# A change to a kernel

A Trainium2 kernel in raw Bass. Each change is traced through the code before it is run; then its result is given, and at the end why.

## The inputs

The reference program's inputs, by name, type and shape:

~~~text
L0_attn_x: float32 [1, 2048, 128]
L0_attn_w_qkv: float32 [128, 384]
L0_attn_w_proj: float32 [128, 128]
L0_ffn_w_gate: float32 [352, 128]
L0_ffn_w_up: float32 [352, 128]
L0_ffn_w_down: float32 [128, 352]
L1_attn_Wq: float32 [128, 128]
L1_attn_Wk: float32 [128, 128]
L1_attn_Wv: float32 [128, 128]
L1_attn_Wo: float32 [128, 128]
L1_ffn_Wqkv: float32 [6, 128, 3072]
L1_ffn_q_scale: float32 [6, 64]
L1_ffn_k_scale: float32 [6, 64]
L1_ffn_Wo: float32 [6, 1024, 128]
L1_ffn_ln_g: float32 [6, 128]
L1_ffn_ln_b: float32 [6, 128]
L1_ffn_W1: float32 [6, 128, 682]
L1_ffn_b1: float32 [6, 682]
L1_ffn_W2: float32 [6, 341, 128]
L1_ffn_b2: float32 [6, 128]
~~~

## The kernel

This version passes the check below. Parts that the changes do not touch are left out, as marked.

~~~python
from collections import namedtuple
from contextlib import ExitStack
import concourse.bass as bass
from concourse import mybir
F32 = mybir.dt.float32
BF16 = mybir.dt.bfloat16
ALU = mybir.AluOpType
ACT = mybir.ActivationFunctionType
AX = mybir.AxisListType
P = 128
N = 2048
NT = N // P
CH = 512
NC = N // CH
TC = CH // P
H = 16
EPS = 1e-5
HD = P // H
G = 4
NG = H // G
VW = HD + 1
TERMS = [(0, 0), (0, 1), (0, 2), (1, 0), (1, 1), (2, 0)]
# ... lines 23 to 28 stand in the diff
        e.wait_ge(s.ln_v, 1)
        e.tensor_scalar(t.stat[:, 16:16 + n], t.stat[:, 0:n], -1.0 / P, None, ALU.mult).then_inc(s.ln_v, 1)
        e.wait_ge(s.ln_v, 2)
        e.tensor_tensor(xn, x, t.stat[:, 16:16 + n].unsqueeze(2).to_broadcast([P, n, P]), ALU.add).then_inc(s.ln_v, 1)
        e.wait_ge(s.ln_a, 1)
        e.tensor_reduce(t.stat[:, 0:n], sq, AX.X, ALU.add).then_inc(s.ln_v, 1)
        e.wait_ge(s.ln_v, 4)
        e.tensor_scalar(t.stat[:, 16:16 + n], t.stat[:, 0:n], 1.0 / P, EPS, ALU.mult, ALU.add).then_inc(s.ln_v, 1)
        e.wait_ge(s.ln_a, 2)
        e.reciprocal(t.stat[:, 0:n], t.stat[:, 32:32 + n]).then_inc(s.ln_v, 1)
        e.wait_ge(s.ln_v, 6)
        e.tensor_tensor(xn, xn, t.stat[:, 0:n].unsqueeze(2).to_broadcast([P, n, P]), ALU.mult).then_inc(s.ln_v, 1)
    def scalar(e):
        e.wait_ge(s.ln_v, 3)
        e.activation(sq, xn, ACT.Square).then_inc(s.ln_a, 1)
        e.wait_ge(s.ln_v, 5)
        e.activation(t.stat[:, 32:32 + n], t.stat[:, 16:16 + n], ACT.Sqrt).then_inc(s.ln_a, 1)
    return vector, scalar
class Names:
    pass
def semaphores(ctx, nc, prefix, names):
    return namedtuple("Semaphores", names)(*[ctx.enter_context(nc.semaphore(prefix + name)) for name in names.split()])
PIECES = [(0, 0), (0, 1), (1, 0), (0, 2), (1, 1), (1, 2)]
RESTS = [(0, 0), (0, 1), (1, 0), (1, 1)]
def attention_inputs(nc, t, prefix, d, wq_dram, wo_dram, out_by_in):
    with ExitStack() as ctx:
        s = semaphores(ctx, nc, prefix, "ln_v ln_a load xT xT_a xT_b wT wprep proj rot turned rest piece v v_set store")
        xn = ctx.enter_context(nc.sbuf_tensor(prefix + "xn", [P, NT, P], F32))
        sq = ctx.enter_context(nc.sbuf_tensor(prefix + "sq", [P, NT, P], F32))
        xT = ctx.enter_context(nc.sbuf_tensor(prefix + "xT", [P, N], F32))
        cos = ctx.enter_context(nc.sbuf_tensor(prefix + "cos", [P, N], F32))
        sin = ctx.enter_context(nc.sbuf_tensor(prefix + "sin", [P, N], F32))
        rot = ctx.enter_context(nc.sbuf_tensor(prefix + "rot", [P, 2, 2, N], F32))
        piece = ctx.enter_context(nc.sbuf_tensor(prefix + "piece", [P, 6, N], BF16))
        wraw = ctx.enter_context(nc.sbuf_tensor(prefix + "wraw", [P, 4, P], F32))
        wall = ctx.enter_context(nc.sbuf_tensor(prefix + "wall", [P, 3, P], F32))
        wrot = ctx.enter_context(nc.sbuf_tensor(prefix + "wrot", [P, 2, P], F32))
        ps = t.ps
        ln_vector, ln_scalar = layer_norm(nc, t, t.x[:, :, :], xn[:, :, :], sq[:, :, :], s, NT)
        with nc.Block() as block:
            @block.sync
            def _(e):
                for i, w in enumerate(wq_dram):
                    e.dma_start(wraw[:, i, :], w).then_inc(s.load, 16)
                e.dma_start(wraw[:, 3, :], wo_dram).then_inc(s.load, 16)
                e.dma_start(cos[:, :], d.rope_cos).then_inc(s.load, 16)
                e.dma_start(sin[:, :], d.rope_sin).then_inc(s.load, 16)
                for n, (i, j) in enumerate(PIECES):
                    e.wait_ge(s.piece, n + 1)
                    e.dma_start(d.pieces[i, j], piece[:, 3 * i + j, :]).then_inc(s.store, 16)
                e.wait_ge(s.store, 96)
            @block.tensor
            def _(e):
                if out_by_in:
                    e.wait_ge(s.load, 96)
                    for i in range(4):
                        e.transpose(ps[:, 4, i * P:(i + 1) * P], wraw[:, i, :], t.ident[:, :]).then_inc(s.wT, 1)
                e.wait_ge(s.ln_v, 7)
                for i in range(NT):
                    e.transpose(ps[:, i // TC, (i % TC) * P:(i % TC + 1) * P], xn[:, i, :], t.ident[:, :]).then_inc(s.xT, 1)
                e.wait_ge(s.xT_a, 1)
                e.wait_ge(s.xT_b, 1)
                e.wait_ge(s.wprep, 5)
                for i in range(2):
                    if i:
                        e.wait_ge(s.rot, 1)
                    for c in range(NC):
                        e.matmul(ps[:, c, :], wall[:, i, :], xT[:, c * CH:(c + 1) * CH], start=True, stop=True)\
                            .then_inc(s.proj, 1)
                    if i:
                        e.wait_ge(s.rot, 2)
                    for c in range(NC):
                        e.matmul(ps[:, 4 + c, :], wrot[:, i, :], xT[:, c * CH:(c + 1) * CH], start=True, stop=True)\
                            .then_inc(s.proj, 1)
                e.wait_ge(s.rot, 3)
                for i in range(NT):
                    e.matmul(ps[:, i // TC, (i % TC) * P:(i % TC + 1) * P], xT[:, i * P:(i + 1) * P], wall[:, 2, :],
                             start=True, stop=True).then_inc(s.v, 1)
            @block.vector
            def _(e):
# ... lines 109 to 123 left out
                e.wait_ge(s.xT, 8)
                e.tensor_copy(xT[:, 0:N // 2], ps[:, 0:2, :].rearrange("p b n -> p (b n)")).then_inc(s.xT_a, 1)
                def products(i):
                    for b, table in ((0, cos), (1, sin)):
                        e.wait_ge(s.proj, 8 * i + 4 * b + 4)
                        e.tensor_tensor(rot[:, i, b, :], ps[:, 4 * b:4 * b + 4, :].rearrange("p b n -> p (b n)"), table[:, :],
                                        ALU.mult).then_inc(s.rot, 1)
                def add(i):
                    e.wait_ge(s.rot, 2 * i + 2)
                    e.tensor_tensor(rot[:, i, 0, :], rot[:, i, 0, :], rot[:, i, 1, :], ALU.add).then_inc(s.turned, 1)
                def take_off(i, j):
                    e.wait_ge(s.piece, PIECES.index((i, j)) + 1)
                    e.tensor_tensor(rot[:, i, 0, :], rot[:, i, 0, :], piece[:, 3 * i + j, :], ALU.subtract).then_inc(s.rest, 1)
                products(0)
                add(0)
                products(1)
                take_off(0, 0)
                add(1)
                for i, j in RESTS[1:]:
                    take_off(i, j)
            @block.scalar
            def _(e):
                ln_scalar(e)
                e.wait_ge(s.xT, NT)
                e.copy(xT[:, N // 2:N], ps[:, 2:4, :].rearrange("p b n -> p (b n)")).then_inc(s.xT_b, 1)
                for i, j in PIECES:
                    if j:
                        e.wait_ge(s.rest, RESTS.index((i, j - 1)) + 1)
                    else:
                        e.wait_ge(s.turned, i + 1)
                    e.copy(piece[:, 3 * i + j, :], rot[:, i, 0, :]).then_inc(s.piece, 1)
                e.wait_ge(s.v, NT)
                e.wait_ge(s.v_set, 1)
                for b in range(NC):
                    e.copy(t.V[:, TC * b:TC * b + TC, 0:H * VW].rearrange("p t (h w) -> p t h w", w=VW)[:, :, :, 0:HD],
                           ps[:, b, :].rearrange("p (t h d) -> p t h d", t=TC, d=HD)).then_inc(s.xT_b, 1)
            @block.gpsimd
            def _(e):
                e.memset(t.V[:, :, :], 1.0).then_inc(s.v_set, 1)
FI = 352
KT = -(-FI // P)
KL = FI - (KT - 1) * P
QB = 16
SCALE_MIN = 1e-12
WN = 2 * KT * P + FI
FN = TC * FI
CLAMP = 1.0
HALVES = 1.5 * 2.0 ** 22
SPLIT = 2.0 ** 22 + 1.0
BELOW = 1.0 - 2.0 ** -24
QUANT_OPS = 11
LOG_EXP = "natural_log_exp_and_others"
TANH_EXP = "exp_and_others"
def linker(e):
    counts = {}
    def link(ins, sem):
        counts[sem] = counts.get(sem, 0) + 1
        ins.then_inc(sem, 1)
        e.wait_ge(sem, counts[sem])
    return link
def attentions(nc, t, a, d):
    units = [(A, c, g) for A in range(2) for c in range(NC) for g in range(NG)]
    NU = len(units)
    tiles_of = lambda u: TC * (units[u][1] + 1) if units[u][0] else NT
    blocks_of = lambda u: units[u][1] + 1 if units[u][0] else KB
    chunk_of = lambda u: NC * units[u][0] + units[u][1]
    def max_blocks(u):
        A, c, g = units[u]
        out = []
        for qt in range(TC):
            for i in range(G // 2):
                for b in range(blocks_of(u)):
                    for odd in range(2):
                        last = A == 1 and b == c
                        out.append((qt, 2 * i + odd, b, P * (qt + 1) if last else CH, last))
        return out
    first_step = [0]
    for u in range(NU):
        first_step.append(first_step[-1] + tiles_of(u))
    STEPS = first_step[-1]
# ... lines 204 to 212 stand in the diff
        completes[until - 1] = u
    def quarter(step, i):
        blocks = plan[step]
        if i % 2 == 0:
            return []
        return blocks[len(blocks) * (i // 2) // 2:len(blocks) * (i // 2 + 1) // 2]
    unit_of_chunk = lambda C: C * NG
    base = [first_step[unit_of_chunk(c + 1)] for c in range(NC)]
    stretch = lambda c, r: r if c < NC - 1 else r * 9 // 8
    step_of = lambda c, r: base[c] + stretch(c, r)
    W_TOP, W_TURN, W_OUT = 3, 20, 21
    SQUARE, SUM_SQ, ROOT = 5, 6, 7
    TOP_X, TURN_X, TOP_H, DOWN = 10, 16, 27, 45
    GATES = (18, 20, 22, 24)
    TURN_H = (42, 43)
    SQUARE_1, SUM_SQ_1, ROOT_1 = 47, 48, 49
    TURN_Y, MAKE_Q, MAKE_K, MAKE_V = 52, 54, 55, 57
    EARLY = {c: max(first_step[unit_of_chunk(NC + c + 1)] + 4, step_of(NC - 1, 66)) + 16 * (c == 1) for c in range(NC - 1)}
    EARLY_SQUARE, EARLY_SUM, EARLY_ROOT, EARLY_TURN = 3, 4, 5, 8
    SETTLED = step_of(NC - 1, 62)
    turn_table = {W_TURN: [("w", 0, 0)], W_OUT: [("w", 0, 1)]}
    for c in range(NC):
        for r, turn in [(TURN_X, ("x", c, 0)), (TURN_Y, ("y", c, 0)), (MAKE_Q, ("qk", c, 0)), (MAKE_K, ("qk", c, 1)),
                        (MAKE_V, ("v", c, 0))] + [(r, ("gate", c, i)) for i, r in enumerate(GATES)] \
                + [(r, ("h", c, i)) for i, r in enumerate(TURN_H)]:
            turn_table.setdefault(step_of(c, r), []).append(turn)
    for c in range(NC - 1):
        turn_table.setdefault(EARLY[c] + EARLY_TURN, []).append(("z", c, 0))
    turns_at = lambda n: turn_table.get(n, [])
    place, pair_of, before, newest = {}, {}, {}, {}
    for n in range(STEPS):
        for p, use in [(0, ("exp", n, 0)), (1, ("exp", n, 1))] + [(i % 2, x) for i, x in enumerate(turns_at(n))]:
            place[use], pair_of[use], before[use] = len(place), p, newest.get(p)
            newest[p] = place[use]
    with ExitStack() as ctx:
        s = semaphores(ctx, nc, "a_", "stack_k0 stack_k1 stack_q0 stack_q1 stack_q2 stack_q3 scored reduced nmax split "
                       "mrow_even mrow_odd st_ready exp_done pv_done os_done onorm rcp oT clear w_load a_load tab stored "
                       "stack1_0 stack1_1 stack1_2 stack1_3 ones1 ln_v ln_p ln_a q_v q_p up_p f_add rot_p wrot "
                       "base w_tab table shifted prepared")
        stack_k = [s.stack_k0, s.stack_k1]
        stack_q = [s.stack_q0, s.stack_q1, s.stack_q2, s.stack_q3]
        stack_1 = [s.stack1_0, s.stack1_1, s.stack1_2, s.stack1_3]
        mrow_stored = [s.mrow_even, s.mrow_odd]
        sb = lambda name, shape, dt=F32: ctx.enter_context(nc.sbuf_tensor("a_" + name, shape, dt))
        QS = sb("QS", [P, NC, H // 2, CH], BF16)
        KS = [t.stack, sb("KS1", [P, H // 2, N], BF16)]
        V = [t.V, sb("V1", [P, NT, H * VW + 32 - VW])]
        wo = [t.wo, sb("wo1", [P, P])]
        Pb = sb("Pb", [P, 2, G, CH])
        OS = sb("OS", [P, 2, CH])
        part = sb("part", [P, 2, G * TC, KB])
        nmax = sb("nmax", [P, 2, G * TC])
        mrow = sb("mrow", [G * TC, 2, 2, P], BF16)
        rcp = sb("rcp", [P, 2, TC * G])
        o_tok = sb("o_tok", [P, TC, P])
        oT = sb("oT", [P, CH])
        w = sb("w", [P, WN])
        wT = sb("wT", [P, 2, KT * P])
        dT = sb("dT", [P, KT, P])
        wraw = sb("wraw", [P, 4, P])
        wall = sb("wall", [P, 3, P])
        wrot = sb("wrot", [P, 2, P])
        xc = sb("xc", [P, TC, P])
        xn = sb("xn", [P, TC, P])
        work = t.early
        tanh = sb("tanh", [P, FI])
        gate_up = sb("gate_up", [P, 2, FI])
        stat = sb("stat", [P, 5, TC])
        top, scale, inverse = sb("top", [P, FN // QB]), sb("scale", [P, FN // QB]), sb("inverse", [P, FN // QB])
        ps = t.ps
        scratch = [work[:, i * FN:(i + 1) * FN] for i in range(3)]
        hidden = work[:, 3 * FN:4 * FN]
        straight = work[:, 0:2 * CH].rearrange("p (i n) -> p i n", i=2)
        crossed = work[:, 2 * CH:4 * CH].rearrange("p (i n) -> p i n", i=2)
        tab = work[:, 4 * CH:6 * CH].rearrange("p (i n) -> p i n", i=2)
        piece = work[:, 6 * CH:9 * CH].bitcast(BF16).rearrange("p (j i n) -> p j i n", j=3, i=2)
        hT = t.X[:, 0:TC * KT * P].rearrange("p (i n) -> p i n", i=TC)
        xT = t.X[:, TC * KT * P:TC * KT * P + CH]
        flat = lambda ap: ap.rearrange("p b n -> p (b n)")
        rows = lambda k: P if k < KT - 1 else KL
        chunk_at = lambda m: m // 2 if m < 2 * NC else m - 2 * NC
        x_chunk = lambda c: t.x[:, TC * c:TC * (c + 1), :]
        O = ps[:, 6, :]
        RING = [4, 5, 7]
        column = lambda h, qt: (h % 2) * (2 * TC) + (h // 2) * TC + qt
        class Slots:
            def __init__(self):
                self.taken = 0
                self.ends = {}
            def take(self):
                self.taken += 1
                return self.taken - 1
        with nc.Block() as block:
            @block.sync
            def _(e):
                paired = lambda x: x.rearrange("(h p d) n -> p d h n", p=2, d=HD)
                def stack_keys(k, pairs):
                    for odd in range(2):
                        for j in range(len(TERMS)):
                            at = 64 * odd + HD * j
                            e.dma_start(KS[0][at:at + HD, pairs, :], paired(d.pieces[1, TERMS[j][1]])[odd][:, pairs, :])\
                                .then_inc(stack_k[k], 16)
                        at = 64 * odd + MROW
                        e.dma_start(KS[0][at:at + 2, pairs, :], d.ones[:, pairs, :]).then_inc(stack_k[k], 16)
                def stack_queries(c, signal):
                    for odd in range(2):
                        for j in range(len(TERMS)):
                            at = 64 * odd + HD * j
                            e.dma_start(QS[at:at + HD, c, :, :],
                                        paired(d.pieces[0, TERMS[j][0]])[odd][:, :, c * CH:(c + 1) * CH])\
                                .then_inc(signal, 16)
                def load_weights():
                    e.wait_ge(s.clear, 1)
                    for i, name in enumerate(("L0_ffn_w_gate", "L0_ffn_w_up")):
                        v = w[:, i * KT * P:(i + 1) * KT * P].rearrange("p (k n) -> p k n", n=P)
                        e.dma_start(v[:, 0:KT - 1, :], a[name][0:(KT - 1) * P, :].rearrange("(k p) n -> p k n", p=P))\
                            .then_inc(s.w_load, 16)
                        e.dma_start(v[0:KL, KT - 1, :], a[name][(KT - 1) * P:FI, :]).then_inc(s.w_load, 16)
                    e.dma_start(w[:, 2 * KT * P:WN], a["L0_ffn_w_down"]).then_inc(s.w_load, 16)
                    for i, name in enumerate(("L1_attn_Wq", "L1_attn_Wk", "L1_attn_Wv", "L1_attn_Wo")):
                        e.dma_start(wraw[:, i, :], a[name]).then_inc(s.a_load, 16)
                    for odd in range(2):
                        at = 64 * odd + MROW
                        e.dma_start(KS[1][at:at + 2, :, :], d.ones).then_inc(s.ones1, 16)
                def load_tables(c):
                    e.wait_ge(s.q_p, QUANT_OPS * (2 * c + 3))
                    for i, table in enumerate((d.rope_cos, d.rope_sin)):
                        e.dma_start(tab[:, i, :], table[:, c * CH:(c + 1) * CH]).then_inc(s.tab, 16)
                def stack_chunk(c):
                    cols = slice(c * CH, (c + 1) * CH)
                    e.wait_ge(s.rot_p, 8 * (c + 1))
                    for j in range(3):
                        e.dma_start(d.pieces[:, j, :, cols].rearrange("i p n -> p i n"), piece[:, j, :, :])\
                            .then_inc(s.stored, 16)
                    e.wait_ge(s.stored, 48 * (c + 1))
                    for odd in range(2):
                        for j in range(len(TERMS)):
                            at = 64 * odd + HD * j
                            e.dma_start(KS[1][at:at + HD, :, cols], paired(d.pieces[1, TERMS[j][1]])[odd][:, :, cols])\
                                .then_inc(stack_1[c], 16)
                    stack_queries(c, stack_1[c])
                def load_layer(after):
                    e.wait_ge(s.pv_done, first_step[NU // 2])
                    e.dma_start(t.base, a["c_base"]).then_inc(s.base, 16)
                    e.wait_ge(s.stored, 48 * NC)
                    e.dma_start(t.w_qkv, a["L1_ffn_Wqkv"][0]).then_inc(s.base, 16)
                    e.dma_start(t.const, a["c_const"]).then_inc(s.base, 16)
                    for i, name in enumerate(("L1_ffn_q_scale", "L1_ffn_k_scale")):
                        v = a[name][0].rearrange("(o d) -> o d", o=1)
                        e.dma_start(t.scales[:, 2 * i, :], v.partition_broadcast(P)).then_inc(s.w_tab, 16)
                        e.dma_start(t.scales[:, 2 * i + 1, 0:ROT], v[:, ROT:LD].partition_broadcast(P)).then_inc(s.w_tab, 16)
                        e.dma_start(t.scales[:, 2 * i + 1, ROT:LD], v[:, 0:ROT].partition_broadcast(P)).then_inc(s.w_tab, 16)
                stack_keys(0, slice(0, 2))
                stack_queries(0, stack_q[0])
                stack_keys(1, slice(2, H // 2))
# ... lines 368 to 375 stand in the diff
                        for odd in range(2):
                            at = 64 * odd + MROW + j
                            e.dma_start(QS[at:at + 1, c, 2 * g:2 * g + 2, :].rearrange("p h n -> p (h n)"),
                                        mrow[2 * TC * odd:2 * TC * (odd + 1), u % 2, j, :]).then_inc(mrow_stored[u % 2], 16)
                    if u in tables_after:
                        load_tables(tables_after[u])
                    if u in stack_after:
                        stack_chunk(stack_after[u])
                        if stack_after[u] == NC - 1:
                            load_layer(u)
                e.wait_ge(s.base, 48)
            @block.gpsimd
            def _(e):
                link = linker(e)
                blocks = lambda ap: ap.rearrange("p (b k) -> p b k", k=QB)
                def quantize(k, out, src, n):
                    wide = lambda ap: ap[:, 0:n // QB].unsqueeze(2).to_broadcast([P, n // QB, QB])
                    ratio, near, far = [x[:, 0:n] for x in scratch]
                    e.wait_ge(s.q_v, 3 * (k + 1))
                    link(e.tensor_scalar(inverse[:, 0:n // QB], inverse[:, 0:n // QB], BELOW, None, ALU.mult), s.q_p)
                    link(e.tensor_tensor(blocks(ratio), blocks(src), wide(inverse), ALU.mult), s.q_p)
                    link(e.tensor_scalar(near, ratio, CLAMP, -CLAMP, ALU.min, ALU.max), s.q_p)
                    link(e.tensor_scalar(near, near, HALVES, HALVES, ALU.add, ALU.subtract), s.q_p)
                    link(e.tensor_scalar(far, ratio, SPLIT, None, ALU.mult), s.q_p)
                    link(e.tensor_tensor(ratio, far, ratio, ALU.subtract), s.q_p)
                    link(e.tensor_tensor(far, far, ratio, ALU.subtract), s.q_p)
                    link(e.tensor_scalar(ratio, far, CLAMP, -CLAMP, ALU.min, ALU.max), s.q_p)
                    link(e.tensor_tensor(far, far, ratio, ALU.subtract), s.q_p)
                    link(e.tensor_tensor(far, far, near, ALU.add), s.q_p)
                    link(e.tensor_tensor(blocks(out), blocks(far), wide(scale), ALU.mult), s.q_p)
                def centre(m):
                    e.wait_ge(s.ln_v, 4 * m + 2)
                    e.tensor_tensor(xc[:, :, :], x_chunk(chunk_at(m)), stat[:, 1, :].unsqueeze(2).to_broadcast([P, TC, P]),
                                    ALU.add).then_inc(s.ln_p, 1)
                def normalise(m):
                    e.wait_ge(s.ln_a, 3 * m + 3)
                    e.wait_ge(s.ln_p, 2 * m + 1)
                    e.tensor_tensor(xn[:, :, :], xc[:, :, :], stat[:, 4, :].unsqueeze(2).to_broadcast([P, TC, P]), ALU.mult)\
                        .then_inc(s.ln_p, 1)
                    e.wait_ge(s.ln_p, 2 * m + 2)
                def gated(c, i):
                    e.wait_ge(s.exp_done, place["gate", c, i] + 1)
                    link(e.tensor_scalar(tanh[:, :], tanh[:, :], 1.0, 0.5, ALU.add, ALU.mult), s.up_p)
                    link(e.tensor_tensor(tanh[:, :], tanh[:, :], gate_up[:, 0, :], ALU.mult), s.up_p)
                    link(e.tensor_tensor(hidden[:, i * FI:(i + 1) * FI], tanh[:, :], gate_up[:, 1, :], ALU.mult), s.up_p)
                def rotate(c):
                    table = lambda i: tab[:, i, :].unsqueeze(1).to_broadcast([P, 2, CH])
                    e.wait_ge(s.exp_done, place["qk", c, 1] + 1)
                    e.wait_ge(s.tab, 32 * (c + 1))
                    link(e.tensor_tensor(straight, straight, table(0), ALU.mult), s.rot_p)
                    link(e.tensor_tensor(crossed, crossed, table(1), ALU.mult), s.rot_p)
                    link(e.tensor_tensor(straight, straight, crossed, ALU.add), s.rot_p)
                    link(e.tensor_copy(piece[:, 0, :, :], straight), s.rot_p)
                    link(e.tensor_tensor(straight, straight, piece[:, 0, :, :], ALU.subtract), s.rot_p)
                    link(e.tensor_copy(piece[:, 1, :, :], straight), s.rot_p)
                    link(e.tensor_tensor(straight, straight, piece[:, 1, :, :], ALU.subtract), s.rot_p)
                    link(e.tensor_copy(piece[:, 2, :, :], straight), s.rot_p)
                def tables():
                    e.wait_ge(s.base, 48)
                    e.wait_ge(s.w_tab, 96)
                    for i in range(4):
                        e.tensor_tensor(t.tab[:, i, :, :], t.base[:, i, :, :],
                                        t.scales[:, i, :].unsqueeze(1).to_broadcast([P, NT, LD]), ALU.mult).then_inc(s.table, 1)
                e.memset(w[:, :], 0.0).then_inc(s.clear, 1)
                e.memset(V[1][:, :, :], 1.0).then_inc(s.clear, 1)
                quantize(0, w[:, :], w[:, :], WN)
                e.wait_ge(s.exp_done, place["w", 0, 1] + 1)
                pair = lambda ap: ap.rearrange("p i (n two) -> p i n two", two=2)
                e.tensor_scalar(pair(wrot[:, :, :])[:, :, :, 0], pair(wall[:, 0:2, :])[:, :, :, 1], -1.0, None,
                                ALU.mult).then_inc(s.wrot, 1)
                e.tensor_copy(pair(wrot[:, :, :])[:, :, :, 1], pair(wall[:, 0:2, :])[:, :, :, 0]).then_inc(s.wrot, 1)
                for c in range(NC):
                    centre(2 * c)
                    normalise(2 * c)
                    if c:
                        e.wait_ge(s.stored, 48 * c)
                    quantize(2 * c + 1, flat(xn[:, :, :]), flat(xn[:, :, :]), CH)
                    for i in range(TC):
                        gated(c, i)
                    quantize(2 * c + 2, hidden, hidden, FN)
# ... lines 456 to 467 left out
            def _(e):
# ... lines 469 to 511 left out
                def chunk_columns(C):
                    e.wait_ge(s.onorm, NG * (C + 1))
# ... lines 514 to 527 left out
                def values(u, kt, half):
                    A, c, g = units[u]
                    n = first_step[u] + kt
# ... lines 531 to 539 left out
                    for h in range(G):
                        at = VW * (G * g + h)
                        mm = e.matmul(O[32 * h:32 * h + 32, lo:hi], V[A][:, kt, at:at + 32], Pb[:, n % 2, h, lo:hi],
# ... lines 543 to 545 left out
                def turn_weights(bank, i):
# ... lines 547 to 552 left out
                    else:
                        for k in range(KT):
                            at = 2 * KT * P + k * P
                            e.transpose(ps[0:rows(k), bank, k * P:(k + 1) * P], w[:, at:at + rows(k)], t.ident[:, :])
# ... lines 557 to 578 left out
                def turn_hidden(bank, c, j):
                    e.wait_ge(s.q_p, QUANT_OPS * (2 * c + 3))
                    for i in range(2):
                        for k in range(KT):
                            at = (2 * j + i) * FI + k * P
                            tr = e.transpose(ps[0:rows(k), bank + i, k * P:(k + 1) * P], hidden[:, at:at + rows(k)],
# ... lines 585 to 604 left out
                def beside(n):
# ... lines 606 to 624 left out
                    for c in range(NC):
                        if n == step_of(c, DOWN):
                            down(c)
                for k, x in enumerate(max_blocks(0)):
# ... lines 629 to 632 left out
                for u, (A, c, g) in enumerate(units):
# ... lines 634 to 637 left out
                    for kt in range(tiles_of(u)):
                        n = first_step[u] + kt
# ... lines 640 to 661 left out
                        if n - 1 in completes:
                            max_rows(completes[n - 1])
# ... lines 664 to 672 left out
                out_rows(NU - 1)
# ... lines 674 to 677 left out
            def _(e):
# ... lines 679 to 726 left out
                def beside(n):
# ... lines 728 to 746 left out
                    for c in range(NC):
                        if n == step_of(c, SQUARE):
                            square(2 * c)
                        if n == step_of(c, ROOT):
                            inverse_root(2 * c)
                        if n == step_of(c, SQUARE_1):
                            square(2 * c + 1)
                        if n == step_of(c, ROOT_1):
# ... lines 755 to 759 left out
                for u, (A, c, g) in enumerate(units):
                    for kt in range(tiles_of(u)):
                        n = first_step[u] + kt
# ... lines 763 to 770 left out
                    e.wait_ge(s.pv_done, first_step[u + 1])
# ... lines 772 to 779 left out
            def _(e):
# ... lines 781 to 851 left out
                def beside(n):
# ... lines 853 to 855 left out
                    for c in range(NC):
                        if n == step_of(c, SUM_SQ):
                            variance(2 * c)
                        if n == step_of(c, TOP_X):
                            e.wait_ge(s.ln_p, 2 * (2 * c) + 2)
                            tops(2 * c + 1, flat(xn[:, :, :]), CH)
                        if n == step_of(c, TOP_H):
                            e.wait_ge(s.up_p, 3 * TC * (c + 1))
                            tops(2 * c + 2, hidden, FN)
                        if n == step_of(c, DOWN):
                            down(c)
                            mean(2 * c + 1)
                        if n == step_of(c, SUM_SQ_1):
# ... lines 869 to 873 left out
                for k, x in enumerate(max_blocks(0)):
# ... lines 875 to 879 left out
                for u, (A, c, g) in enumerate(units):
                    C = chunk_of(u)
                    for kt in range(tiles_of(u)):
                        n = first_step[u] + kt
                        for v, k, x in plan[n]:
                            reduce_block(v, k, *x)
                        if n - 1 in completes:
                            max_rows(completes[n - 1])
                        if n in completes:
                            unit_maxima(completes[n])
# ... lines 890 to 898 left out
                out_rows(NU - 1)
# ... lines 900 to 905 left out
LD = 64
LH = 16
HALF = LH // 2
INNER = LH * LD
# ... lines 910 to 933 left out
def layers(nc, t, a):
    with ExitStack() as ctx:
# ... lines 936 to 981 left out
        with nc.Block() as block:
# ... lines 983 to 1084 left out
            def _(e):
# ... lines 1086 to 1090 left out
                def project(l, T, i, b):
# ... lines 1092 to 1100 left out
                    at = i * INNER + b * CH
                    e.matmul(ps[:, (V_BANK[T] if i == 2 else 0) + b, :], XS[:, T * P:(T + 1) * P], w_qkv[:, at:at + CH],
                             start=True, stop=True).then_inc(s.v_ready if i == 2 else s.a_ready, 1)
                def turn(l, T, r):
# ... lines 1105 to 1113 left out
                    for j in range(4):
                        at = (4 * (r % 2) + j) * P
                        tr = e.transpose(ps[:, TURN_BANK[r], j * P:(j + 1) * P], hat[:, i, at:at + P], t.ident[:, :])
                    tr.then_inc(s.t_ready, 1)
                def scores(l, T, f):
# ... lines 1119 to 1126 left out
                    for k in range(4):
                        j = 4 * f + k
                        for w in range(4):
                            half = LD * (w % 2)
                            at = LD * (2 * k + w // 2)
                            mm = e.matmul(ps[half:half + LD, bank, at:at + LD], qT[:, T % 2, j, w, :, :],
# ... lines 1133 to 1147 left out
                def values(l, T, f):
# ... lines 1149 to 1154 left out
                    for k in range(4):
                        j = 4 * f + k
                        out = ps[:, O_BANK[f], k * P:(k + 1) * P].rearrange("p (a w q) -> p w a q", a=2, w=2)
                        for odd in range(2):
                            source = V[:, T % 3, :] if odd else V_earlier[:, T % 2, :]
                            for h in range(2):
                                at = (2 * j + h) * LD
                                mm = e.matmul(out[LD * h:LD * (h + 1), odd, :, :], source[:, at:at + LD],
# ... lines 1163 to 1185 left out
                def attend(l):
                    for T in range(NT):
                        ahead = T + 1 < NT
# ... lines 1189 to 1197 left out
                        if ahead:
# ... lines 1199 to 1211 left out
                        if ahead:
# ... lines 1213 to 1223 left out
                def gate_up(l, c, k):
# ... lines 1225 to 1232 left out
                    for to, at, signal in ((bank, MI, s.gate), (bank + 1, 0, s.up)):
                        e.matmul(ps[0:rows(k), to, :], w_1[:, at + k * P:at + k * P + rows(k)], xn[:, c * CH:(c + 1) * CH],
# ... lines 1235 to 1283 left out
            def _(e):
# ... lines 1285 to 1345 left out
                def attend(l):
                    for T in range(NT):
                        ahead = T + 1 < NT
# ... lines 1349 to 1354 left out
                        if ahead:
# ... lines 1356 to 1359 left out
                        if ahead:
# ... lines 1361 to 1372 left out
                        if ahead:
# ... lines 1374 to 1417 left out
            def _(e):
# ... lines 1419 to 1490 left out
                def attend(l):
                    for T in range(NT):
                        ahead = T + 1 < NT
# ... lines 1494 to 1499 left out
                        if not ahead:
# ... lines 1501 to 1503 left out
                        if ahead:
# ... lines 1505 to 1507 left out
                        if ahead:
# ... lines 1509 to 1513 left out
                        if ahead:
# ... lines 1515 to 1685 left out
def kernel(**inputs):
# ... lines 1687 to 1692 left out
    named = {f"in_{name}_dram": value for name, value in arrays.items()}
    a = {name: nc.dram_tensor(f"in_{name}_dram", value.shape, mybir.dt.from_np(value.dtype), kind="ExternalInput").ap()
         for name, value in arrays.items()}
# ... lines 1696 to 1699 left out
~~~

## The check

Each version is built for the chip and then run in the instruction-level simulator with its race detector on. The run must end, and the outputs must be finite and agree with the reference within bounds. A version can fail by a data race, a semaphore race, a deadlock, NaN or inf, wrong values, a read of memory that it has not written, or a refusal by the build. The simulator fills memory that was never written with NaN and refuses most reads of bytes that still belong to an earlier tile. The race detector takes semaphore waits and drains, with what follows from them, as order. Queue order serves between TensorE's matmuls and transposes, except in the row-tile case below; on another engine it does not order a compute instruction's write after an earlier compute instruction's read, whatever the distance. It also counts as data races, when nothing orders them, two engines on one PSUM bank and 32-partition quadrant, reads included; two matmuls from different row tiles of one tiling mode into one bank and quadrant; and two Pool instructions in which different Q7 cores both read or both write the same 16 partitions, the cores being counted from each operand's start partition. A wait on an engine's compute instruction covers its earlier compute instructions. Most reads of SBUF or PSUM bytes last written under another tensor's name are refused, padding included.

## Change 1, to the kernel above

~~~diff
--- before.py
+++ after.py
@@ -23,6 +23,7 @@
 MROW = HD * len(TERMS)
 KB = 4
 LEAD = 3
+BLOCK_START = 80
 def layer_norm(nc, t, x, xn, sq, s, n):
     def vector(e):
         e.tensor_reduce(t.stat[:, 0:n], x, AX.X, ALU.add).then_inc(s.ln_v, 1)
@@ -204,9 +205,18 @@
     plan = [[] for _ in range(STEPS)]
     start = []
     completes = {}
+    causal = NU // 2
+    start_of = lambda u: first_step[u - 1] - LEAD
+    width_before = [0]
+    for u in range(causal, NU):
+        width_before.append(width_before[-1] + sum(BLOCK_START + x[3] for x in max_blocks(u)))
+    ahead = lambda u: min(start_of(causal) + (first_step[NU - 1] - first_step[causal - 1]) * width_before[u - causal]
+                          // width_before[-1], first_step[u] - LEAD)
     for u in range(1, NU):
         blocks = list(enumerate(max_blocks(u)))
-        at, until = first_step[u - 1] - LEAD, first_step[u] - LEAD
+        at, until = start_of(u), first_step[u] - LEAD
+        if u >= causal:
+            at, until = ahead(u), min(ahead(u + 1) if u + 1 < NU else until, until)
         for k, x in blocks:
             step = at + k * (until - at) // len(blocks)
             (plan[step] if step >= 0 else start).append((u, k, x))
@@ -368,8 +378,10 @@
                 for c in range(1, NC):
                     stack_queries(c, stack_q[c])
                 load_weights()
-                tables_after = {max(u for u in range(NU) if first_step[u] <= step_of(c, 48)): c for c in range(NC)}
-                stack_after = {min(u for u in range(NU) if first_step[u] >= step_of(c, 62)): c for c in range(NC)}
+                complete = {u: n + LEAD for n, u in completes.items()} | {0: 0}
+                tables_after = {max(u for u in range(NU) if complete[u] <= step_of(c, 48)): c for c in range(NC)}
+                stack_after = {min(u for u in range(NU) if complete[u] >= step_of(c, 62)): c for c in range(NC)}
+                print(complete, tables_after, stack_after, [step_of(c, 48) for c in range(NC)], [len(x) for x in plan])
                 for u, (A, c, g) in enumerate(units):
                     e.wait_ge(s.split, 2 * u + 2)
                     for j in range(2):
~~~

### Trace

1. Hunks in order.
   - Hunk 1 adds the constant `BLOCK_START = 80`.
   - Hunk 2 gives units `u >= causal` new `at` and `until` values. This moves entries of `plan` and keys of `completes`, and so the order of score blocks (PSUM ring), `reduce_block`, `unit_maxima` and `max_rows` against `part`, `nmax` and `mrow`.
   - Hunk 3 chooses `tables_after` and `stack_after` from `complete` instead of `first_step`, and adds a host-side `print`. It moves DMAs on `s.tab`, `s.stored` and `stack_1[c]`, touching `tab`, `piece`, `KS[1]` and `QS`.

2. Unit geometry. `units` has 2·4·4 = 32 entries, so `NU` = 32 and `causal` = 16. Units with A = 0 take 16 tiles each, so `first_step[u]` = 16u up to 256. Units with A = 1 take 4, 8, 12 or 16 tiles. `first_step[20]` = 272, `[24]` = 304, `[28]` = 352, `[31]` = 400, and `STEPS` = 416. `start_of(16)` = 240 − 3 = 237.

3. Widths. `x[3]` is the width in the tuple `(qt, 2 * i + odd, b, P * (qt + 1) if last else CH, last)`. For chunk c there are 16(c+1) blocks. Their widths sum to 8192c + 5120, and the start charge is 1280(c+1). The results are 6400, 15872, 25344 and 34816. Four units each give `width_before[-1]` = 329728. The list has 17 entries, and `ahead` is called for indices 0 to 15 only, since unit 31 takes its own `until`. No index error follows.

4. Starts, as 237 + 160·wb // 329728 (400 − 240 = 160):
   - u = 16..19: 237, 240, 243, 246.
   - u = 20..23: 249, 257, 264, 272.
   - u = 24..27: 280, 292, 304, 317.
   - u = 28: wb = 190464, and 160·190464 = 30474240, quotient 92, so 329.
   - u = 29..31: 346, 363, 380. Unit 31 ends at 397.
   Each is below `first_step[u] - LEAD`, so the `min` never cuts. The untils are distinct, so no `completes` key is overwritten, and each window is non-empty. Every unit keeps its blocks in unit order.

5. Table of `complete`, which is (until − 1) + 3. For u < 16 it is 16u − 1. For later units: 16→242, 17→245, 18→248, 19→251, 20→259, 21→266, 22→274, 23→282, 24→294, 25→306, 26→319, 27→331, 28→348.

6. Are the table loads still placed well? `step_of(c, 48)` is 112, 176, 240, and 256 + 54 = 310. The largest unit not above each is 7 (111), 11 (175), 15 (239) and 25 (306). For c = 3, unit 25's last block step is 303. `load_tables(3)` also waits `QUANT_OPS * 9` on `q_p`, whose tops come at `step_of(3, TOP_H)` = 286. The rotation then needs the `("qk", 3, 1)` turn at `step_of(3, 55)` = 317. Nothing in that chain needs a later step, so no cycle arises here.

7. Stack points. `step_of(c, 62)` is 126, 190, 254, and 256 + 558 // 8 = 325. The smallest unit not below each is 8 (127), 12 (191), 20 (259), and for c = 3 unit 27, because 26 has 319 and 27 has 331. Under the old rule the last two were units 16 (256) and 26 (328).

8. Does chunk 2 arrive in time? Sync issues `stack_chunk(2)` after `e.wait_ge(s.split, 42)`, which unit 20 meets around step 257. Unit 24, the first user of chunk 2, starts at 280. Pool's `e.wait_ge(s.stored, 48 * c)` with c = 3 wants 144 from this same call; the quantization it guards follows `step_of(3, TOP_X)` = 267. That order leaves several steps of slack.

9. Does chunk 3 arrive in time? Unit 28 is the first with A = 1 and c = 3. Its scores need query columns 1536..2047 of `QS` and keys of the last block from `KS[1]`. Both are written only by `stack_chunk(3)`, which signals `stack_1[3]`. Unit 28 has 64 blocks in 346 − 329 = 17 steps, and k·17 // 64 = 0 for k = 0..3, so `plan[329]` holds four of its blocks.

10. What must happen before sync reaches `stack_chunk(3)`? The loop body for u = 27 begins `e.wait_ge(s.split, 2 * u + 2)`, so 56. Unit 27 has `completes[328] = 27`. On the vector queue, step 328 runs `unit_maxima(27)`, and step 329 runs, in printed order:
    `for v, k, x in plan[n]: reduce_block(v, k, *x)`
    `if n - 1 in completes: max_rows(completes[n - 1])`.
    Thus vector attends to unit 28's blocks 0..3 before `max_rows(27)`.

11. Could `split` be raised for unit 27 earlier than `max_rows`? `mrow` has G·TC = 16 partitions, while `nmax` has 128 partitions with 16 columns, so a transpose through TensorE stands between. TensorE prints its own `if n - 1 in completes: max_rows(completes[n - 1])`, also in step 329. Vector's `max_rows` is the matching half. The bodies of `max_rows` and `reduce_block` and the TensorE wait on `stack_1` are left out; the names, shapes and positions are what is printed.

12. The chain therefore closes:
    - Vector step 329 waits for scores of unit 28.
    - Those scores wait for `stack_1[3]`.
    - The DMAs behind it follow sync's wait for `split` ≥ 56.
    - `split` = 56 comes from `max_rows(27)`, behind the same reductions on vector.
    The Trainium skill states that the VectorE queue is strict FIFO, so vector cannot skip to `max_rows`. DMAs do not wait on semaphores themselves; the issuing sequencer does, so sync cannot issue `stack_chunk(3)` early. A deeper PSUM ring gives no relief, since the missing item is data and not a bank.

13. Compare the old plan as a test of that reading. Unit 28 started at 352 − 16 + 4 − 3, that is `first_step[27] - LEAD` = 337. Chunk 3 was stacked after unit 26, whose until was 325, so its `max_rows` fell at step 325, twelve steps before 337. The passing version had no overlap; the new one has reduction and release in one step, in the wrong order.

14. Remaining places. `mrow` and `nmax` alternate by parity while units now complete as little as three steps apart (239, 242, 245). Sync serves one unit at a time with `mrow_stored[u % 2]`; the guards on reuse lie in left-out lines. The new MROW row writes into `QS` for unit 17 onward touch layer 0 rows of chunk 0, whose unit 1 ended long before. The `print` uses only host values. No on-chip tensor grows and no operand form changes.

15. Weighing: the cycle at step 329 depends on fixed program order, so it would appear on every schedule. A missing `stack_1` wait would turn it into a race, but passing code with this semaphore array per chunk makes a wait far likelier. A parity-buffer race around steps 240..250 is possible but unproven. The forecast is a deadlock: TensorE held at unit 28's first scores, vector at their reduction, sync at `split` 56.

Verdict before the run: it deadlocks (chance of passing: 7 in 100).

### Result

The version deadlocked.

~~~text
DeadlockException: Deadlock detected!
simulate(): machine quiescent with 11 timeline(s) still parked — deadlock:
  Core 0: PE waits for SP, SP waits for DVE, DVE waits for PE.
  The program has branches, so an instruction said to be still to come may never run.
  Core 0: PE is stuck at I-10055 (EventSemaphore, just before kernel.py:510): a_stack1_3 (Sem144) is 0 and must be >= 384. SP I-574 (DMACopy, kernel.py:361) would add 16, but comes 7 instructions after I-565, where SP is stuck; 23 more instructions would add to it.
  Core 0: SP is stuck at I-565 (DMACopy, kernel.py:390): a_split (Sem126) is 54 and must be >= 56. DVE I-18495 (TensorCopy, kernel.py:813) would add 1, but comes 5 instructions after I-18486, where DVE is stuck; 9 more instructions would add to it.
  Core 0: DVE is stuck at I-18486 (TensorReduce, kernel.py:800): a_scored (Sem123) is 1476 and must be >= 1477. PE I-10056 (Matmult, kernel.py:510) would add 1, but comes 1 instruction after I-10055, where PE is stuck; 271 more instructions would add to it.
~~~

## Trying a fix

Step 12: PE's a_stack1_3 0 of 384, SP's a_split 54 of 56 and DVE's a_scored 1476 of 1477 close that cycle. The repair must start unit 28 after unit 27's `max_rows`, with 27's end and the stacking point unmoved; each later chunk's first unit gets this gap.

~~~diff
--- before.py
+++ after.py
@@ -217,5 +217,6 @@
         at, until = start_of(u), first_step[u] - LEAD
         if u >= causal:
-            at, until = ahead(u), min(ahead(u + 1) if u + 1 < NU else until, until)
+            at = ahead(u) + LEAD * (u > causal and u % NG == 0)
+            until = min(ahead(u + 1) if u + 1 < NU else until, until)
         for k, x in blocks:
             step = at + k * (until - at) // len(blocks)
~~~

Units 20, 24 and 28 now start at 252, 283 and 332; every end stays, so `max_rows(27)` in step 329 precedes unit 28's scores and `split` can reach 56. The windows keep 5, 9 and 14 steps, none empty, and the stacking points do not move. The remaining risk is a semaphore or buffer race among units completed early, or a score lookahead in left-out lines; neither looks likely. Chance of passing: 82 in 100.

The patched version passed the check.

The run confirms that the shift opens the ring; the patched version was not run on a chip. It cures the fault: scores needing chunk 3 start behind its release. It gives up three steps of the early start for units 20, 24 and 28, though only unit 28 was caught. "The repair must start unit 28 after" is too strong: choosing unit 26 in `stack_after` would likely serve too.

## Why change 1 failed

The rule comes from the code and the message: each queue waits in program order, so in every queue that holds both, the work that releases a chunk has to precede the work that waits for that chunk. Before the change the lines were protected by a lead of several steps between the unit behind which sync stacked the last chunk and that chunk's first scores. The Trainium skill, on its page "PSUM — Partial Sum Buffer", calls the VectorE queue strict FIFO and has matmuls start in program order, so a chip would hang too (inferred, not run).

The trace in hindsight. The forecast was right, by the real cause. Steps 9 to 12 decided it.

False side facts:
- Step 5: "For u < 16 it is 16u − 1". Unit 0 is set to 0.
- Step 9: "Both are written only by `stack_chunk(3)`". `stack_queries(3, stack_q[3])` wrote the same part of `QS` for layer 0; only the layer 1 queries come from `stack_chunk(3)` alone.
- Step 14: "for unit 17 onward touch layer 0 rows of chunk 0". Only units up to 19 use chunk 0; units 20 to 31 use chunks 1 to 3.

The wait on `stack_1` and the bodies of `max_rows` and `reduce_block` were left out; the message confirms the wait and the order. The parity-buffer doubt of step 14 stays in the patched version, where every unit's last step of the plan is unchanged, and its check reported no fault.

To carry over. When work is scheduled earlier, compare the first step that needs each loaded chunk with the step whose result releases its load. In a shared step, check which of the two comes first in each queue.
